# A change to a kernel

A Trainium2 kernel in raw Bass. Each change is traced through the code before it is run; then its result is given, and at the end why.

## The inputs

From the reference program:

~~~python
kernel_name = 'mk_hybrid_d1_jaxref_r4_432eb4'
~~~

The reference program's inputs, by name, type and shape:

~~~text
L0_attn_a_x: float32 [16, 512, 256]
L0_attn_a_ln1_w: float32 [256]
L0_attn_a_ln1_b: float32 [256]
L0_attn_a_ln2_w: float32 [256]
L0_attn_a_ln2_b: float32 [256]
L0_attn_a_time_decay: float32 [256]
L0_attn_a_time_first: float32 [256]
L0_attn_a_time_mix_k: float32 [1, 1, 256]
L0_attn_a_time_mix_v: float32 [1, 1, 256]
L0_attn_a_time_mix_r: float32 [1, 1, 256]
L0_attn_a_w_key: float32 [256, 256]
L0_attn_a_w_value: float32 [256, 256]
L0_attn_a_w_recept: float32 [256, 256]
L0_attn_a_w_output: float32 [256, 256]
L0_attn_a_f_time_mix_k: float32 [1, 1, 256]
L0_attn_a_f_time_mix_r: float32 [1, 1, 256]
L0_attn_a_f_w_key: float32 [256, 1024]
L0_attn_a_f_w_recept: float32 [256, 256]
L0_attn_a_f_w_value: float32 [1024, 256]
L0_attn_b_conv_w: float32 [256, 1, 4]
L0_attn_b_conv_b: float32 [256]
L0_attn_b_W_r: float32 [256, 256]
L0_attn_b_b_r: float32 [256]
L0_attn_b_W_i: float32 [256, 256]
L0_attn_b_b_i: float32 [256]
L0_attn_b_log_a: float32 [256]
L0_attn_b_W_out: float32 [256, 256]
L0_attn_b_gamma: float32 [256]
L0_ffn_scores: float32 [1024, 8]
L0_ffn_expert_weights: float32 [1024, 2]
L0_ffn_expert_indices: int32 [1024, 2]
L0_ffn_w1: float32 [8, 256, 1024]
L0_ffn_w2: float32 [8, 1024, 256]
L0_ffn_bias: float32 [256]
~~~

## The kernel

This version passes the check below. Parts that the changes do not touch are left out, as marked.

~~~python
import concourse.bass as bass
from concourse import mybir
from collections import namedtuple
from contextlib import ExitStack
F32 = mybir.dt.float32
F32R = mybir.dt.float32r
I32 = mybir.dt.int32
ALU = mybir.AluOpType
ACT = mybir.ActivationFunctionType
B, T, D = 16, 512, 256
P = 128
DC = D // P
TC = T // P
FF = 1024
FC = FF // P
E, TOPK = 8, 2
NB = 2
NTOK = NB * T
NASG = NTOK * TOPK
NCH = NTOK // P
NT = NASG // P + E - 1
SEGS = NASG // P
EPS = 1e-5
EPS_RMS = 1e-6
LOGIT_CAP = 40.0
TINY = 2.0 ** -60
LOG_TERMS = range(15, 1, -2)
LOG_STEPS = 6 + len(LOG_TERMS) - 1 + 4
VECS = ["ln1_w", "ln1_b", "ln2_w", "ln2_b", "decay", "first", "mix_k", "mix_v", "mix_r", "fmix_k", "fmix_r",
        "conv_b", "b_r", "b_i", "log_a", "conv0", "conv1", "conv2", "conv3"]
COL = {name: DC * n for n, name in enumerate(VECS)}
ORDER = [2, 3, 4, 5, 6, 0, 1, 7, 8, 9, 10, 11, 12, 13, 14, 15]
REC_TURN = [4, 5, 6, 7, 8, 9, 10, 10, 11, 12, 12, 13, 14, 15, 16, 16]
DOUBLE = 10
TAIL = 16
TURNS = range(-1, TAIL + 1)
# ... lines 37 to 42 stand in the diff
HAT_IN_MIDDLE = 14
HI_OF_MIXES = (9, 10, 12)
HI_OF_RECS = (5, 6, 7, 9, 10)
SQUARES = (5, 6, 7, 8, 9, 10, 14, 15)
ROWS_MID = (0, 1)
SWAPPED = ((8, 12), (10, 13), (11, 14))
RING = ["k0", "k1", "v0", "v1", "r0", "r1", "f0", "f1", "f2", "f3", "f4", "gr0", "gr1", "gi0", "gi1", "f5", "f6", "f7"]
PLACES = {3: "bcd", 4: "abcd", 5: "abcd", 6: "abcd", 7: "abcd", 8: "abcd",
          11: "bcd", 12: "bcd", 13: "bcd", 14: "axbcd", 15: "axbcd", 16: "abcd"}
TILE_AT = {key: n for n, key in enumerate((i, place) for i in TURNS for place in PLACES.get(i, ""))}
assert len(TILE_AT) == 2 * NT
TURN_OF = {n: i for (i, _), n in TILE_AT.items()}
NORM_TURN = [3, 10]
EARLY = [i for i in TURNS if i < REC_TURN[0] and i not in PLACES]
RecBufs = namedtuple("RecBufs", "xc cv cv_parts rg ig aa om hs fo")
class Steps:
    def __init__(self, sem, names, runs):
        self.sem, self.names, self.runs = sem, names, runs
    def count(self, run, name):
        return run * len(self.names) + self.names.index(name) + 1
def await_step(eng, steps, run, name):
    if run < 0:
        return
    eng.wait_ge(steps.sem, steps.count(min(run, steps.runs - 1), name))
def numbered(name, n):
    return [f"{name}{k}" for k in range(n)]
def mixes(i):
    return 0 <= i < B
# ... lines 71 to 80 left out
def hybrid_kernel(nc, x, vecs, bias_row, gamma_row, w_key, w_value, w_recept, w_output, f_w_key, f_w_recept,
                  f_w_value, w_r_t, w_i_t, w_out_t, expert_weights, expert_indices, w1, w2, out):
    ctx = ExitStack()
    with ctx:
        def sb(name, shape, dt=F32):
            return ctx.enter_context(nc.sbuf_tensor(name, shape, dt))
        def sem(name):
            return ctx.enter_context(nc.semaphore(name))
# ... lines 89 to 100 left out
        gamma = sb("gamma", [P, D])
        bias = sb("bias", [P, D])
        wk = sb("wk", [P, DC, D])
        wv = sb("wv", [P, DC, D])
        wr = sb("wr", [P, DC, D])
        wo = sb("wo", [P, DC, D])
        fwk = [sb(f"fwk_{part}", [P, DC, FF], F32R) for part in ("hi", "lo")]
        fwr = sb("fwr", [P, DC, D])
        fwv = sb("fwv", [P, FC, D])
        gw = [sb(f"gw_{part}", [P, 2, DC, D], F32R) for part in ("hi", "lo")]
        gwo = sb("gwo", [P, DC, D])
        xf = sb("xf", [P, NCH, D])
        rows_ring = sb("rows_ring", [P, NX, TC, D])
        y = sb("y", [P, TC, D])
        z = y
        xhat = [sb(f"xhat{n}", [P, TC, D]) for n in range(2)]
# ... lines 117 to 137 left out
        dec = sb("dec", [P, 2, DC, T])
        diff = dec[:, 0]
        num = dec[:, 0]
        xfk_whole = dec[:, 1]
        dv = dec[:, 1]
        mixed = dec[:, 1]
        xfk_hi = sb("xfk_hi", [P, DC, T], F32R)
        hid = sb("hid", [P, NHID, T])
        sf = sb("sf", [P, TC, D])
        with nc.sbuf_tensor("lead", [P, place_of_a], F32), \
             nc.sbuf_tensor("parts", [P, 3, DC, T], F32R) as parts:
            cv_parts1 = [parts[:, 0], parts[:, 1]]
            xfk = [xfk_hi, parts[:, 2]]
        space = sb("space", [P, place_of_a + 3 * DC * T])
        def recurrence_set(whole, cv_parts):
            xc = carved(whole, 0, DC, T + 3)
            cv, rg, ig, aa, om = (carved(whole, DC * (T + 3) + n * DC * T, DC, T) for n in range(5))
            fo = rg.rearrange("p a (b n) -> p (a b) n", n=D)
            return RecBufs(xc, cv, cv_parts, rg, ig, aa, om, rg, fo)
        rec_sets = [recurrence_set(space, cv_parts1), recurrence_set(timely, cv_parts2)]
        fwk_whole = space[:, 0:DC * FF].rearrange("p (c n) -> p c n", c=DC)
        gw_whole = space[:, DC * FF:DC * FF + 2 * DC * D].rearrange("p (g c n) -> p g c n", g=2, c=DC)
        ssq = sb("ssq", [P, TC])
        msq = sb("msq", [P, TC])
        rms = sb("rms", [P, TC])
        square = sb("square", [P, D])
        ew = sb("ew", [P, DC * FF + FC * D])
# ... lines 165 to 171 stand in the diff
        xst = sb("xst", [P, DC, P])
        ys = sb("ys", [P, D])
        choice_w = sb("choice_w", [P, NCH, TOPK])
# ... lines 175 to 181 stand in the diff
            return ew[0:rows, note_at[0] - n:note_at[0]]
        choice_i = note(NCH, P * TOPK).bitcast(I32)
        choice_f = note(NCH, P * TOPK).rearrange("c (k p) -> c k p", k=TOPK)
        spread = [note(NCH, P) for k in range(TOPK)]
        onehot, rank = note(P, P), note(P, P)
        segs_before, segs_all, experts_before, experts_upto = (note(P, P) for _ in range(4))
        tile_no, past = note(P, NT), note(P, NT)
        ones, share = note(P, 1), note(P, 1)
        expert_at, ntiles, ends, starts = (note(P, 1) for _ in range(4))
        ntiles_i = note(P, 2).bitcast(I32)
        psum = ctx.enter_context(nc.psum_tensor("psum", [P, 8, T], F32))
        bank_t = psum[:, 0:DC, :]
        rows_t = psum[:, 0:2, :].rearrange("p a (b n) -> p (a b) n", n=D)
        ring = {name: psum[:, 2 + n % 3, :] for n, name in enumerate(RING)}
        rows4 = psum[:, 5:7, :].rearrange("p a (b n) -> p (a b) n", n=D)
        bank_e = psum[:, 7, :]
        token_table = nc.dram_tensor("token_table", (NT * P, 1), I32, kind="Internal").ap()
        xf_rows = nc.dram_tensor("xf_rows", (NTOK, D), F32, kind="Internal").ap()
        ys_rows = nc.dram_tensor("ys_rows", (NT * P, D), F32, kind="Internal").ap()
        x_loaded = [sem(f"x_loaded{n}") for n in range(2)]
        passed = sem("passed")
        consts_loaded = sem("consts_loaded")
        consts_made = sem("consts_made")
        cols_made = sem("cols_made")
        split_his = sem("split_his")
        split_los = sem("split_los")
        kvr_loaded = sem("kvr_loaded")
# ... lines 209 to 248 left out
        zsum = steps("zsum", ["z"], B)
        mix2 = steps("mix2", ["d"] + numbered("k", DC) + numbered("r", DC), B)
        mix2_hi = steps("mix2_hi", ["hi"], B)
        mix2_lo = steps("mix2_lo", ["lo"], B)
        fk = steps("fk", numbered("f", FC), B)
        relu = steps("relu", numbered("f", FC), B)
        sq = steps("sq", numbered("f", FC), B)
        fr = steps("fr", ["f"], B)
        fr_out = steps("fr_out", ["s"], B)
        fv = steps("fv", numbered("f", FC), B)
        comb = steps("comb", ["a", "g", "x"], B)
        conv = steps("conv", [f"c{j}{c}" for j in (2, 1, 0) for c in range(DC)], B)
        conv_hi = steps("conv_hi", ["hi"], B)
        conv_lo = steps("conv_lo", ["lo"], B)
        gates = steps("gates", numbered("r", DC) + numbered("i", DC), B)
        gates_out = steps("gates_out", numbered("r", DC) + numbered("i", DC) + ["w"], B)
        decays_made = steps("decays_made", numbered("a", DC), B)
        root = steps("root", ["ln", "sc"], B)
        gin = steps("gin", ["in"], B)
        gin_b = steps("gin_b", ["b"], B)
        rec_na = steps("rec_na", ["na"], B - len(SQUARES))
        squares = steps("squares", numbered("q", DC), len(SQUARES))
        rec_om = steps("rec_om", ["om"], B)
        rec = steps("rec", ["h0", "h1"], B)
        rproj = steps("rproj", ["o"], B)
        sumsq = steps("sumsq", numbered("s", TC), B)
        fin = steps("fin", ["ms"] + numbered("f", TC), B)
        fin_pow = steps("fin_pow", ["p"], B - 1)
# ... lines 277 to 283 stand in the diff
        table_zeroed = sem("table_zeroed")
        table_written = sem("table_written")
        table_loaded = sem("table_loaded")
        lnf = steps("lnf", numbered("st", NCH) + numbered("ag", NCH) + ["neg", "v0"], 2)
        experts_rstd = sem("experts_rstd")
        experts_hat = steps("experts_hat", numbered("h", NCH), 2)
        xf_stored = sem("xf_stored")
        w1_loaded = sem("w1_loaded")
        w2_loaded = sem("w2_loaded")
        gathered = [sem(f"gathered{n}") for n in range(2)]
        xs_t = sem("xs_t")
        xst_ready = sem("xst_ready")
        up = steps("up", ["a", "b"], 2 * NT)
        gelu = steps("gelu", ["a", "b"], 2 * NT)
# ... lines 298 to 304 stand in the diff
        def wide(ap, n):
            return ap[:].unsqueeze(1).to_broadcast([P, n, D])
        def col(name, c):
            return vec[:, COL[name] + c:COL[name] + c + 1]
        def rows_of(b):
            return xf[:, TC * b:TC * (b + 1), :] if b < NB else rows_ring[:, (b - NB) % NX]
        def load_turn(b):
            return max(b - 2, REC_TURN[ORDER.index(b - NX)] + 1 if NB + NX <= b < B else 0)
        def without_experts(p):
            return sum(b >= NB for b in ORDER[:p + 1]) - 1
        def await_apart(eng, semaphore, value):
            eng.wait_ge(semaphore, value)
            eng.sem_inc(passed, 1)
        @block.sync
        def _(sp):
            def load_x(b):
                if b >= NB + NX:
                    n = without_experts(ORDER.index(b - NX))
                    sp.wait_ge(out_stored[n % 3], 16 * (n // 3 + 1))
                await_step(sp, ln1, b - 2, f"st{TC - 1}")
                sp.dma_start(rows_of(b), x[b].rearrange("(c p) d -> p c d", p=P)).then_inc(x_loaded[b % 2], 16)
            def load_weight(dst, src, loaded):
                sp.dma_start(dst, src.rearrange("(c p) n -> p c n", p=P)).then_inc(loaded, 16)
            load_x(0)
            sp.dma_start(vec[:], vecs).then_inc(consts_loaded, 16)
            sp.dma_start(choice_i, expert_indices.rearrange("(c p) k -> c (p k)", p=P)).then_inc(idx_loaded, 16)
            for dst, src in ((wk, w_key), (wv, w_value), (wr, w_recept)):
                load_weight(dst[:], src, kvr_loaded)
# ... lines 333 to 337 left out
            sp.dma_start(bias[:], bias_row.partition_broadcast(P)).then_inc(weights_loaded, 16)
            sp.dma_start(gamma[:], gamma_row.partition_broadcast(P)).then_inc(weights_loaded, 16)
            sp.dma_start(choice_w[:], expert_weights.rearrange("(c p) k -> p c k", p=P)).then_inc(weights_loaded, 16)
            sp.wait_ge(consts_made, 5)
            sp.dma_start(token_table.rearrange("(p t) a -> p (t a)", p=P),
                         xs[0][:, 0:NT].bitcast(I32)).then_inc(table_zeroed, 16)
            def load_expert(n):
                if n % NT == 0:
                    sp.wait_ge(xf_stored, 16 * (n // NT + 1))
                e = sp.value_load(table[0:1, n % NT:n % NT + 1], min_val=0, max_val=E - 1)
                if n:
                    await_step(sp, up, n - 1, "b")
                sp.dma_start(ew1, w1[bass.DynSlice(e, 1)].rearrange("a (c p) n -> p (a c) n", p=P)).then_inc(w1_loaded, 16)
                if n:
                    sp.wait_ge(tiles_done, n)
                sp.dma_start(ew2, w2[bass.DynSlice(e, 1)].rearrange("a (c p) n -> p (a c) n", p=P)).then_inc(w2_loaded, 16)
            def normalised_out(f):
                if f == 0:
                    sp.wait_ge(table_written, 16 * NCH * TOPK)
                    sp.dma_start(token_of_slot[:], token_table.rearrange("(t p) a -> p (t a)", p=P),
                                 allow_slow_non_contiguous=True).then_inc(table_loaded, 16)
                await_step(sp, experts_hat, f, f"h{NCH - 1}")
                sp.dma_start(xf_rows.rearrange("(c p) d -> p c d", p=P), xfn).then_inc(xf_stored, 16)
            def store(p):
                sp.wait_ge(res.sem, res.count(p, "o"))
                sp.dma_start(out[ORDER[p]].rearrange("(c p) d -> p c d", p=P), rows_of(ORDER[p]))\
                    .then_inc(out_stored[without_experts(p) % 3], 16)
            def load_next(i, place):
                n = TILE_AT.get((i, place))
                if n is not None and n + 1 < 2 * NT and (n + 1) % NT:
                    load_expert(n + 1)
            def turn(i):
                late = [p for p in LATE if REC_TURN[p] + 1 == i]
                for b in range(2, B):
                    if i == load_turn(b) and b - NX not in [ORDER[p] for p in late]:
                        load_x(b)
                if i in NORM_TURN:
                    normalised_out(NORM_TURN.index(i))
                    if NORM_TURN.index(i) == 0:
                        sp.wait_ge(route.sem, route.count(0, "tab"))
                    load_expert(NORM_TURN.index(i) * NT)
                for place in "axbcd":
                    load_next(i, place)
                    for p in late if place == "b" else []:
                        store(p)
                        if i == load_turn(ORDER[p] + NX):
                            load_x(ORDER[p] + NX)
                for p in range(B):
                    if REC_TURN[p] == i < TAIL - 1 and p not in LATE and ORDER[p] >= NB:
                        store(p)
            def tail():
                for place in "abc":
                    load_next(TAIL, place)
                for p in (13, 14, 15):
                    store(p)
            load_x(1)
            for i in range(0, TAIL):
                turn(i)
            tail()
            for b in range(NB):
                for c in range(0, TC, 2):
# ... lines 399 to 404 stand in the diff
        @block.gpsimd
        def _(pool):
            pool.memset(ident[:], 0.0).then_inc(consts_made, 1)
            pool.memset(xs[0][:], 0.0).then_inc(consts_made, 1)
            pool.memset(half_neg[:], -0.5).then_inc(consts_made, 1)
            pool.memset(half[:], 0.5).then_inc(consts_made, 1)
            pool.iota(token_id[:], pattern=[[P, NCH]], base=0, channel_multiplier=1).then_inc(consts_made, 1)
            pool.wait_ge(consts_made, 5)
            pool.affine_select(out=ident[:], in_=ident[:], compare_op=ALU.not_equal, fill=1.0, base=0,
                               pattern=[[-1, P]], channel_multiplier=1).then_inc(consts_made, 1)
            pool.memset(euler[:], 2.718281828459045).then_inc(consts_made, 1)
            pool.wait_ge(consts_made, 7)
            def decay_power():
                pool.wait_ge(log_steps, 1)
                pool.tensor_tensor(la[0][:], euler[:], la[3][:], ALU.pow).then_inc(exp_made, 1)
            def routing_masks():
                def by_expert(mask):
                    return mask.rearrange("q (e s) -> q e s", s=SEGS)
                for k in range(TOPK):
                    pool.memset(spread[k], 0.0).then_inc(masks_made, 1)
                pool.memset(segs_before, 1.0).then_inc(masks_made, 1)
                pool.memset(segs_all, 1.0).then_inc(masks_made, 1)
                pool.memset(experts_before, float(P // SEGS)).then_inc(masks_made, 1)
                pool.memset(experts_upto, 1.0 / SEGS).then_inc(masks_made, 1)
                pool.memset(ones, 1.0).then_inc(masks_made, 1)
                pool.memset(share, 1.0 / SEGS).then_inc(masks_made, 1)
                pool.iota(tile_no, pattern=[[1, NT]], base=0, channel_multiplier=0,
                          allow_small_or_imprecise_dtypes=True).then_inc(masks_made, 1)
                pool.wait_ge(masks_made, 9)
                for k in range(TOPK):
                    pool.affine_select(out=by_expert(spread[k]), in_=by_expert(spread[k]), compare_op=ALU.not_equal,
                                       fill=float(P), base=k * NCH, pattern=[[0, E], [-1, SEGS]],
# ... lines 437 to 454 left out
            def scale_rows(dst, src, n, col0, st):
                for c in range(dst.shape[1]):
                    pool.tensor_scalar(dst[:, c, :], src[:, c, :], negmean[n][:, c:c + 1],
                                       rstd[n][:, col0 + c:col0 + c + 1], ALU.add, ALU.mult).then_inc(st.sem, 1)
            def norm1(b):
# ... lines 460 to 467 left out
                await_apart(pool, hat1.sem, hat1.count(b, "pow"))
                scale_rows(xhat[0], rows_of(b), 0, TC, hat1)
            def keep1(b):
# ... lines 471 to 475 left out
                await_apart(pool, hat1.sem, hat1.count(b, "keep"))
                scale_rows(y, rows_of(b), 0, 0, keep_y)
                if b >= NB:
                    pool.wait_ge(keep_y.sem, keep_y.count(b, f"y{TC - 1}"))
                    pool.tensor_tensor(rows_of(b), rows_of(b), wide(bias, TC), ALU.add).then_inc(plus_bias.sem, 1)
            def norm2(b):
# ... lines 482 to 487 left out
                await_apart(pool, hat2.sem, hat2.count(b, "pow"))
                scale_rows(xhat[1], z, 1, 0, hat2)
            def keep2(b):
                pool.wait_ge(zsum.sem, zsum.count(b, "z"))
                await_step(pool, plus_bias, b - NB, "b")
                pool.tensor_tensor(rows_of(b), rows_of(b), z[:], ALU.add).then_inc(plus_z.sem, 1)
            def norm3(p):
# ... lines 495 to 502 left out
                else:
                    pool.wait_ge(tiles_done, NT)
                    await_step(pool, tr_rec, previous(p, hat_of), "t")
                await_apart(pool, hat3.sem, hat3.count(p, "pow"))
                scale_rows(rec_hat[hat_of(p)], rows_of(ORDER[p]), 2, 0, hat3)
            def keep3(p):
                if ORDER[p] >= NB:
                    pool.wait_ge(hat3.sem, hat3.count(p, f"h{TC - 1}"))
                    pool.tensor_tensor(rows_of(ORDER[p]), rows_of(ORDER[p]), wide(bias, TC), ALU.add)\
                        .then_inc(plus_bias2.sem, 1)
            def gated_input(p):
# ... lines 514 to 516 left out
                pool.tensor_tensor(s.ig[:], s.ig[:], s.cv[:], ALU.mult).then_inc(gin.sem, 1)
            def scaled_input(p):
# ... lines 519 to 521 left out
                pool.tensor_tensor(s.ig[:], s.ig[:], s.om[:], ALU.mult).then_inc(gin_b.sem, 1)
            def mean_power(p):
                pool.wait_ge(fin.sem, fin.count(p, "ms"))
                power(rms[:], msq[:], fin_pow.sem)
            def residual(p):
                pool.wait_ge(fin.sem, fin.count(p, f"f{TC - 1}"))
                await_step(pool, plus_bias2, without_experts(p), "b")
                pool.wait_ge(hat3.sem, hat3.count(p, f"h{TC - 1}"))
                pool.tensor_tensor(rows_of(ORDER[p]), rows_of(ORDER[p]), rec_sets[set_of(p)].fo, ALU.add).then_inc(res.sem, 1)
            def scatter_tokens():
                pool.wait_ge(route.sem, route.count(0, "slot"))
                pool.wait_ge(table_zeroed, 16)
                for c in range(NCH):
                    for k in range(TOPK):
                        n = k * NCH + c
                        pool.indirect_dma_start(
                            out=token_table, out_offset=bass.IndirectOffsetOnAxis(ap=slot_i[:, n:n + 1], axis=0),
                            in_=token_id[:, c:c + 1], in_offset=None).then_inc(table_written, 16)
            def norm_power(f):
                await_step(pool, lnf, f, "v0")
                pool.tensor_tensor(rstd[3][:, 0:NCH], varis[3][:, 0:NCH], half_neg[:, 0:NCH], ALU.pow).then_inc(experts_rstd, 1)
            def gather(n):
                if n >= 2 * NT:
                    return
                if n % NT == 0:
                    pool.wait_ge(table_loaded, 16)
                    pool.wait_ge(xf_stored, 16 * (n // NT + 1))
                if n >= 2:
                    pool.wait_ge(xs_t, n - 1)
                t = n % NT
                pool.indirect_dma_start(out=xs[n % 2][:], out_offset=None, in_=xf_rows,
# ... lines 553 to 565 stand in the diff
                    gather(n + 2)
            def turn(i):
                p = only_rec(i)
                next_gather(i, "a")
                if p is not None:
                    keep3(p)
                if i == NORM_TURN[0]:
                    gather(0)
                    gather(1)
                if mixes(i + 1):
                    norm1(i + 1)
                if i < 0:
                    decay_power()
                    routing_masks()
                if i == 2:
                    scatter_tokens()
                next_gather(i, "x")
                next_gather(i, "b")
                if p is not None:
                    gated_input(p)
                next_gather(i, "c")
                if p is not None:
                    scaled_input(p)
                if mixes(i):
                    norm2(i)
                    keep2(i)
                next_gather(i, "d")
                if i + 1 in REC_TURN and i + 1 != MERGE_TURN:
# ... lines 594 to 618 left out
            def double_turn(i, p, q):
# ... lines 620 to 628 left out
                gather(NT)
                gather(NT + 1)
# ... lines 631 to 691 left out
        def _(act):
# ... lines 693 to 815 left out
            def tile_columns(n):
# ... lines 817 to 819 left out
                nc.scalar.activation(xst[:].rearrange("p a n -> p (a n)"), bank_e[:, 0:D], ACT.Copy).then_inc(xst_ready, 1)
            def gelu_of(n, half_no):
                if n == NT:
                    await_step(act, tr_rec, HAT_IN_HIDDEN[-1], "t")
                await_step(act, up, n, "ab"[half_no])
                nc.scalar.activation(hidt[:, 4 * half_no:4 * half_no + 4, :].rearrange("p j n -> p (j n)"), bank_e,
                                     ACT.Gelu).then_inc(gelu.sem, 1)
            def rows_back(n):
                t = n % NT
                act.wait_ge(tiles_done, n + 1)
                if n:
                    act.wait_ge(y_stored, 16 * n)
                nc.scalar.activation(ys[:], bank_e[:, 0:D], ACT.Copy).then_inc(y_out, 1)
                act.wait_ge(y_out, n + 1)
                act.dma_start(ys_rows[t * P:(t + 1) * P, :], ys[:]).then_inc(y_stored, 16)
# ... lines 835 to 1246 left out
        def _(pe):
# ... lines 1248 to 1346 left out
            def tile_in(n):
# ... lines 1348 to 1350 left out
                for c in range(DC):
                    last = nc.tensor.transpose(bank_e[:, c * P:(c + 1) * P], xs[n % 2][:, c * P:(c + 1) * P], ident[:])
                last.then_inc(xs_t, 1)
            def tile_up(n, half_no):
# ... lines 1355 to 1359 left out
                for j in range(4):
                    for c in range(DC):
                        at = (4 * half_no + j) * P
                        last = nc.tensor.matmul(bank_e[:, j * P:(j + 1) * P], ew1[:, c, at:at + P], xst[:, c, :],
                                                start=c == 0, stop=c == DC - 1)
                last.then_inc(up.sem, 1)
            def tile_down(n):
                await_step(pe, gelu, n, "b")
                pe.wait_ge(w2_loaded, 16 * (n + 1))
                for j in range(FC):
                    last = nc.tensor.matmul(bank_e[:, 0:D], hidt[:, j, :], ew2[:, j, :], start=j == 0, stop=j == FC - 1)
                last.then_inc(tiles_done, 1)
            def routing_spread():
                pe.wait_ge(masks_made, 17)
                pe.wait_ge(route.sem, route.count(0, "idx"))
                for k in range(TOPK):
                    nc.tensor.matmul(bank_e[:, 0:P], spread[k], choice_f[:, k, :], start=k == 0, stop=k == TOPK - 1)
                nc.tensor.matmul(bank_e[:, P:P + 1], experts_before, ones, start=True, stop=True).then_inc(route_pe.sem, 1)
            def routing_counts():
                pe.wait_ge(route.sem, route.count(0, "rank"))
                nc.tensor.matmul(bank_e[:, P + 1:P + 2], segs_all, rank[:, P - 1:P], start=True, stop=True)\
                    .then_inc(route_pe.sem, 1)
            def routing_products():
                pe.wait_ge(route.sem, route.count(0, "ni"))
                nc.tensor.matmul(bank_e[:, P + 2:P + 3], segs_before, rank[:, P - 1:P], start=True, stop=False)
                nc.tensor.matmul(bank_e[:, P + 2:P + 3], experts_before, ntiles, start=False, stop=True)
                nc.tensor.matmul(bank_e[:, P + 3:P + 4], experts_upto, ntiles, start=True, stop=True).then_inc(route_pe.sem, 1)
            def slot_products():
                pe.wait_ge(route.sem, route.count(0, "pos"))
                for e in range(E):
                    last = nc.tensor.matmul(bank_e[:, 16:16 + SEGS], rank, ident[:, e * SEGS:(e + 1) * SEGS],
# ... lines 1391 to 1396 stand in the diff
                now, next_, channel = mixes(i), mixes(i + 1), mixes(i - 1)
                a, x, b, c, d = (TILE_AT.get((i, place)) for place in "axbcd")
                if a is not None:
                    tile_in(a)
                if i - 1 not in EARLY:
                    value_columns(i)
                if a is not None:
                    tile_up(a, 0)
                if i - 1 not in EARLY:
                    recept_columns(i)
                if a is not None:
                    tile_up(a, 1)
                freed(ev2, i - 1, "e1")
                freed(fin, last_rec(i - 1), f"f{TC - 1}")
                if p is not None:
                    transposes_rec(p)
                channel_key(i - 1, 0)
                channel_key(i - 1, 1)
                if a is not None:
                    tile_down(a)
                if x is not None:
                    tile_in(x)
                if p is not None:
                    freed(ev3, p, "c1")
                if p is None:
                    freed(ev2, i - 1, "e1")
                receptances(i - 1)
                if x is not None:
# ... lines 1425 to 1757 left out
        def _(dve):
# ... lines 1759 to 1764 left out
            def exponent():
                dve.wait_ge(consts_loaded, 16)
                step(nc.vector.scalar_tensor_tensor(t, x_, -1.0, x_, ALU.mult, ALU.min))
            def log_of_sigmoid():
                dve.wait_ge(exp_made, 1)
                step(nc.vector.tensor_scalar(t, s_, 2.0, None, ALU.add))
                step(nc.vector.reciprocal(t, t))
                step(nc.vector.tensor_tensor(s_, s_, t, ALU.mult))
                step(nc.vector.tensor_tensor(s2, s_, s_, ALU.mult))
                step(nc.vector.tensor_scalar(q, s2, 1.0 / LOG_TERMS[0], None, ALU.mult))
                for n in LOG_TERMS[1:]:
                    step(nc.vector.scalar_tensor_tensor(q, q, 1.0 / n, s2, ALU.add, ALU.mult))
                step(nc.vector.scalar_tensor_tensor(q, q, 1.0, s_, ALU.add, ALU.mult))
                step(nc.vector.tensor_scalar(t, x_, 0.0, 4.0, ALU.min, ALU.mult))
                step(nc.vector.scalar_tensor_tensor(log_a4[:], q, -8.0, t, ALU.mult, ALU.add))
                step(nc.vector.tensor_scalar(log_a8[:], log_a4[:], 2.0, None, ALU.mult))
# ... lines 1781 to 1784 left out
            def norm_stats(src, n, st, run, chunks, first=0):
                for c in range(first, chunks):
                    nc.vector.bn_stats(stats[n][:, c, :], src[:, c, :]).then_inc(st.sem, 1)
                await_apart(dve, st.sem, st.count(run, f"st{chunks - 1}"))
# ... lines 1789 to 1791 left out
                nc.vector.tensor_scalar(negmean[n][:, 0:chunks], moments[n][:, 0:chunks, 0], -1.0, None, ALU.mult)\
                    .then_inc(st.sem, 1)
                nc.vector.tensor_scalar(varis[n][:, 0:chunks], moments[n][:, 0:chunks, 1], EPS, None, ALU.add)\
                    .then_inc(st.sem, 1)
            def stats_in(b):
# ... lines 1797 to 1800 left out
                nc.vector.tensor_scalar(varis[0][:, TC:2 * TC], moments[0][:, 0:TC, 1], 1.0 + EPS, EPS * EPS,
                                        ALU.mult, ALU.add).then_inc(ln1.sem, 1)
            def mixed_part(st, dst, m):
                for c in range(DC):
                    nc.vector.scalar_tensor_tensor(dst[:, c, :], diff[:, c, :], col(m, c), xn[:, c, 0:T],
                                                   ALU.mult, ALU.add).then_inc(st.sem, 1)
# ... lines 1807 to 1853 left out
            def weights_ahead(b):
                for c in range(DC):
                    dve.wait_ge(kvr_out.sem, kvr_out.count(b, f"k{c}"))
                    nc.vector.tensor_tensor_scan(top[:, c, 1:T + 1], decay[:, c:c + 1].to_broadcast([P, T]), kc[:, c, :],
                                                 -1e30, ALU.add, ALU.max).then_inc(tops.sem, 1)
            def weights_now(b):
                was = top[:, :, 0:T]
                dve.wait_ge(kvr.sem, kvr.count(b, "r1"))
                for c in range(DC):
                    dve.wait_ge(tops.sem, tops.count(b, f"m{c}"))
                    nc.vector.scalar_tensor_tensor(g[:, c, :], kc[:, c, :], col("first", c), was[:, c, :],
                                                   ALU.add, ALU.subtract).then_inc(weight_now.sem, 1)
                dve.wait_ge(weight_now.sem, weight_now.count(b, "q1"))
                nc.vector.tensor_scalar(g[:], g[:], LOGIT_CAP, None, ALU.min).then_inc(weight_now.sem, 1)
            def weights_decayed(b):
# ... lines 1869 to 1872 left out
                for c in range(DC):
                    nc.vector.scalar_tensor_tensor(dec[:, 0, c, :], was[:, c, :], decay[:, c:c + 1], top[:, c, 1:T + 1],
                                                   ALU.add, ALU.subtract).then_inc(decays_in.sem, 1)
                await_step(dve, mix2_lo, b - 1, "lo")
                nc.vector.tensor_tensor(dec[:, 1], kc[:], top[:, :, 1:T + 1], ALU.subtract).then_inc(decays_in.sem, 1)
            def beta_sums(b):
                dve.wait_ge(decays_out.sem, decays_out.count(b, "dec"))
                for c in range(DC):
                    nc.vector.tensor_tensor_scan(beta[:, c, 1:T + 1], dec[:, 0, c, :], dec[:, 1, c, :], 0.0,
                                                 ALU.mult, ALU.add).then_inc(betas.sem, 1)
            def decayed_values(b):
# ... lines 1884 to 1886 left out
                nc.vector.tensor_tensor(dv, dec[:, 1], vc[:], ALU.mult).then_inc(decayed.sem, 1)
            def weighted_values(b):
                dve.wait_ge(weight_made.sem, weight_made.count(b, "g"))
                dve.wait_ge(decayed.sem, decayed.count(b, "dv"))
                nc.vector.tensor_tensor(gv[:], g[:], vc[:], ALU.mult).then_inc(weighted.sem, 1)
            def alpha_sums(b):
                dve.wait_ge(decayed.sem, decayed.count(b, "dv"))
                for c in range(DC):
                    nc.vector.tensor_tensor_scan(alpha[:, c, 1:T + 1], dec[:, 0, c, :], dv[:, c, :], 0.0,
                                                 ALU.mult, ALU.add).then_inc(alphas.sem, 1)
            def numerators(b):
                dve.wait_ge(alphas.sem, alphas.count(b, "a1"))
                dve.wait_ge(weighted.sem, weighted.count(b, "gv"))
                nc.vector.tensor_tensor(num, alpha[:, :, 0:T], gv[:], ALU.add).then_inc(numerator.sem, 1)
            def denominators(b):
                dve.wait_ge(betas.sem, betas.count(b, "b1"))
                dve.wait_ge(weight_made.sem, weight_made.count(b, "g"))
                nc.vector.tensor_tensor(den[:], beta[:, :, 0:T], g[:], ALU.add).then_inc(denominator.sem, 1)
            def gated(b):
                dve.wait_ge(inverse_made.sem, inverse_made.count(b, "inv"))
                dve.wait_ge(kvr_out.sem, kvr_out.count(b, "r1"))
                nc.vector.scalar_tensor_tensor(den[:], sr[:], 1.0, den[:], ALU.add, ALU.mult).then_inc(mixture.sem, 1)
                dve.wait_ge(mixture.sem, mixture.count(b, "gate"))
                dve.wait_ge(numerator.sem, numerator.count(b, "num"))
                nc.vector.tensor_tensor(mixed, den[:], num, ALU.mult).then_inc(mixture.sem, 1)
            def residual_mid(b):
                dve.wait_ge(proj.sem, proj.count(b, "o"))
                dve.wait_ge(keep_y.sem, keep_y.count(b, f"y{TC - 1}"))
                nc.vector.tensor_tensor(z[:], rows_t, y[:], ALU.add).then_inc(zsum.sem, 1)
# ... lines 1916 to 1919 left out
            def gated_values(b):
                dve.wait_ge(fr_out.sem, fr_out.count(b, "s"))
                dve.wait_ge(fv.sem, fv.count(b, f"f{FC - 1}"))
                for part in (slice(0, TC // 2), slice(TC // 2, TC)):
                    nc.vector.scalar_tensor_tensor(sf[:, part, :], sf[:, part, :], 1.0, rows4[:, part, :],
                                                   ALU.add, ALU.mult).then_inc(comb.sem, 1)
            def combine(b):
                dve.wait_ge(comb.sem, comb.count(b, "g"))
                dve.wait_ge(plus_z.sem, plus_z.count(b, "z"))
                nc.vector.tensor_tensor(rows_of(b), sf[:], rows_of(b), ALU.add).then_inc(comb.sem, 1)
            def rows_scaled(dst, src, n, col0, st, run):
                dve.wait_ge(st.sem, st.count(run, "pow"))
                for c in range(TC):
                    nc.vector.tensor_scalar(dst[:, c, :], src[:, c, :], negmean[n][:, c:c + 1],
                                            rstd[n][:, col0 + c:col0 + c + 1], ALU.add, ALU.mult).then_inc(st.sem, 1)
# ... lines 1935 to 1939 left out
            def third_stats(p):
                b = ORDER[p]
                if b < NB:
                    dve.wait_ge(merged.sem, merged.count(0, f"q{TC * (b + 1) - 1}"))
# ... lines 1944 to 1947 left out
            def taps(p):
                s = rec_sets[set_of(p)]
                dve.wait_ge(ev3.sem, ev3.count(p, "c1"))
                for j in (2, 1, 0):
                    for c in range(DC):
                        if j < 2:
                            dve.wait_ge(conv.sem, conv.count(p, f"c{j + 1}{c}"))
                        nc.vector.scalar_tensor_tensor(s.cv[:, c, :], s.xc[:, c, j:j + T], col(f"conv{j}", c), s.cv[:, c, :],
                                                       ALU.mult, ALU.add).then_inc(conv.sem, 1)
# ... lines 1957 to 1964 left out
            def scales(p):
# ... lines 1966 to 1968 left out
                else:
                    run = len([q for q in range(p) if q not in SQUARES])
                    dve.wait_ge(decays_made.sem, decays_made.count(p, "a1"))
                    nc.vector.tensor_tensor(s.om[:], s.aa[:], s.aa[:], ALU.mult).then_inc(rec_na.sem, 1)
                    dve.wait_ge(rec_na.sem, rec_na.count(run, "na"))
                nc.vector.tensor_scalar(s.om[:], s.om[:], -1.0, -TINY, ALU.add, ALU.min).then_inc(rec_om.sem, 1)
            def recur(p):
# ... lines 1976 to 1978 left out
                for c in range(DC):
                    nc.vector.tensor_tensor_scan(s.hs[:, c, :], s.aa[:, c, :], s.ig[:, c, :], 0.0, ALU.mult, ALU.add)\
                        .then_inc(rec.sem, 1)
            def mean_square(p):
                dve.wait_ge(sumsq.sem, sumsq.count(p, f"s{TC - 1}"))
                nc.vector.tensor_scalar(msq[:], ssq[:], 1.0 / D, EPS_RMS, ALU.mult, ALU.add).then_inc(fin.sem, 1)
            def finish(p):
# ... lines 1986 to 1991 left out
                for c in range(TC):
                    nc.vector.scalar_tensor_tensor(s.fo[:, c, :], rows_t[:, c, :], rms[:, c:c + 1], gamma[:],
                                                   ALU.mult, ALU.mult).then_inc(fin.sem, 1)
            def route_first():
                dve.wait_ge(idx_loaded, 16)
                nc.vector.tensor_copy(choice_f, choice_i.rearrange("c (p k) -> c k p", k=TOPK)).then_inc(route.sem, 1)
            def route_ranks():
                dve.wait_ge(route_pe.sem, route_pe.count(0, "spread"))
                nc.vector.tensor_copy(expert_at, bank_e[:, P:P + 1]).then_inc(route.sem, 1)
                dve.wait_ge(route.sem, route.count(0, "expert"))
                nc.vector.tensor_scalar(onehot, bank_e[:, 0:P], expert_at, None, ALU.is_equal).then_inc(route.sem, 1)
                dve.wait_ge(route.sem, route.count(0, "one"))
                nc.vector.tensor_tensor_scan(rank, ones.to_broadcast([P, P]), onehot, 0.0, ALU.mult, ALU.add)\
                    .then_inc(route.sem, 1)
            def route_counts():
                dve.wait_ge(route_pe.sem, route_pe.count(0, "counts"))
                nc.vector.tensor_scalar(ntiles_i[:, 0:1], bank_e[:, P + 1:P + 2], float(P - 1), None, ALU.add)\
                    .then_inc(route.sem, 1)
                dve.wait_ge(route.sem, route.count(0, "n"))
                nc.vector.tensor_scalar(ntiles_i[:, 1:2], ntiles_i[:, 0:1], P.bit_length() - 1, None,
                                        ALU.logical_shift_right).then_inc(route.sem, 1)
                dve.wait_ge(route.sem, route.count(0, "nf"))
                nc.vector.tensor_copy(ntiles, ntiles_i[:, 1:2]).then_inc(route.sem, 1)
            def route_second():
                dve.wait_ge(route_pe.sem, route_pe.count(0, "ends"))
                nc.vector.tensor_scalar(starts, bank_e[:, P + 2:P + 3], -1.0, None, ALU.add).then_inc(route.sem, 1)
                nc.vector.tensor_copy(ends, bank_e[:, P + 3:P + 4]).then_inc(route.sem, 1)
                dve.wait_ge(route.sem, route.count(0, "end"))
                nc.vector.scalar_tensor_tensor(rank, rank, starts, onehot, ALU.add, ALU.mult).then_inc(route.sem, 1)
                nc.vector.tensor_scalar(past, tile_no, ends, None, ALU.is_ge).then_inc(route.sem, 1)
            def route_third():
                dve.wait_ge(route_pe.sem, route_pe.count(0, "experts"))
# ... lines 2024 to 2029 stand in the diff
                else:
                    await_step(dve, comb, 0, "x")
                for c in range(TC):
                    nc.vector.bn_stats(stats[3][:, c, :], xf[:, c, :]).then_inc(lnf.sem, 1)
            def experts_norm(f):
                if f:
                    await_step(dve, res, ORDER.index(NB - 1), "o")
                else:
                    await_step(dve, comb, NB - 1, "x")
                norm_stats(xf, 3, lnf, f, NCH, TC)
            def experts_rows(f):
                dve.wait_ge(experts_rstd, f + 1)
                for c in range(NCH):
                    nc.vector.tensor_scalar(xfn[:, c, :], xf[:, c, :], negmean[3][:, c:c + 1], rstd[3][:, c:c + 1],
                                            ALU.add, ALU.mult).then_inc(experts_hat.sem, 1)
            def merge_bias(f):
                for c in range(NCH):
                    await_step(dve, experts_hat, f, f"h{c}")
# ... lines 2048 to 2059 stand in the diff
                nc.vector.tensor_tensor(lo[:], whole, hi[:].bitcast(F32), ALU.subtract).then_inc(split_los, 1)
            def early_turn(i):
                now, channel = mixes(i), mixes(i - 1)
                if i < 0:
                    stats_in(0)
                    dve.wait_ge(vec_made, 3)
                    exponent()
                    rows_in()
                    log_of_sigmoid()
                    route_first()
                if i == 1:
                    route_counts()
                if channel:
                    second_differences(i - 1)
                    channel_mix_key(i - 1)
                    channel_mix_high(i - 1)
                    channel_mix_receptance(i - 1)
                    channel_mix_low(i - 1)
                if now:
                    weights_now(i)
                    weights_decayed(i)
                    stats_in(i + 1)
                    beta_sums(i)
                    decayed_values(i)
                    weighted_values(i)
                    alpha_sums(i)
                    denominators(i)
                    numerators(i)
# ... lines 2088 to 2316 left out
            def gated_input(p):
# ... lines 2318 to 2320 left out
                nc.vector.tensor_tensor(s.ig[:], s.ig[:], s.cv[:], ALU.mult).then_inc(gin.sem, 1)
            def scaled_input(p):
# ... lines 2323 to 2325 left out
                nc.vector.tensor_tensor(s.ig[:], s.ig[:], s.om[:], ALU.mult).then_inc(gin_b.sem, 1)
            def residual(p):
                dve.wait_ge(fin.sem, fin.count(p, f"f{TC - 1}"))
                await_step(dve, plus_bias2, without_experts(p), "b")
                nc.vector.tensor_tensor(rows_of(ORDER[p]), rows_of(ORDER[p]), rec_sets[set_of(p)].fo, ALU.add)\
# ... lines 2331 to 2380 left out
def kernel(**inputs):
# ... lines 2382 to 2394 left out
    packed = np.concatenate([v.reshape(2, 128).T for v in vectors], axis=1)
# ... lines 2396 to 2407 left out
    out = nc.dram_tensor("out", (B, T, D), F32, kind="ExternalOutput").ap()
# ... lines 2409 to 2411 left out
~~~

## The check

Each version is built for the chip and then run in the instruction-level simulator with its race detector on. The run must end, and the outputs must be finite and agree with the reference within bounds. A version can fail by a data race, a semaphore race, a deadlock, NaN or inf, wrong values, a read of memory that it has not written, or a refusal by the build. The simulator fills memory that was never written with NaN and refuses most reads of bytes that still belong to an earlier tile. The race detector takes semaphore waits and drains, with what follows from them, as order. Queue order serves between TensorE's matmuls and transposes, except in the row-tile case below; on another engine it does not order a compute instruction's write after an earlier compute instruction's read, whatever the distance. It also counts as data races, when nothing orders them, two engines on one PSUM bank and 32-partition quadrant, reads included; two matmuls from different row tiles of one tiling mode into one bank and quadrant; and two Pool instructions in which different Q7 cores both read or both write the same 16 partitions, the cores being counted from each operand's start partition. A wait on an engine's compute instruction covers its earlier compute instructions. Most reads of SBUF or PSUM bytes last written under another tensor's name are refused, padding included.

## Change 1, to the kernel above

~~~diff
--- before.py
+++ after.py
@@ -37,6 +37,7 @@
 MERGE_TURN = 9
 LATE = (7, 10)
 NX = 6
+NPICK = 4
 NHID = 3
 SECOND_SET = (14,)
 HAT_IN_HIDDEN = (5, 7)
@@ -165,7 +166,7 @@
         ew1 = ew[:, 0:DC * FF].rearrange("p (c n) -> p c n", c=DC)
         ew2 = ew[:, DC * FF:].rearrange("p (c n) -> p c n", c=FC)
         xfn = ew[:, 0:NCH * D].rearrange("p (c n) -> p c n", n=D)
-        picked = ew[:].rearrange("p (c k n) -> p c k n", c=NCH, k=TOPK)
+        picked = sb("picked", [P, NPICK, D])
         hidt = sb("hidt", [P, FC, P])
         rec_hat = [xhat[0], xhat[1], hidt[:].rearrange("p (c a) n -> p c (a n)", c=TC)]
         xs = [sb(f"xs{n}", [P, D]) for n in range(2)]
@@ -175,7 +176,7 @@
         slot_i = sb("slot_i", [P, NCH * TOPK], I32)
         token_id = sb("token_id", [P, NCH], I32)
         token_of_slot = sb("token_of_slot", [P, NT], I32)
-        table = sb("table", [1, NT], I32)
+        table = sb("table", [1, NT + 2], I32)
         note_at = [DC * FF]
         def note(rows, n):
             note_at[0] += n
@@ -277,7 +278,7 @@
         res = steps("res", ["o"], B)
         last_pow = steps("last_pow", ["ln", "p"], 1)
         route = steps("route", ["idx", "expert", "one", "rank", "n", "nf", "ni", "start", "end", "pos", "past", "tab",
-                                "slot"], 1)
+                                "slot", "used0", "used1"], 1)
         route_pe = steps("route_pe", ["spread", "counts", "ends", "slots", "experts"], 1)
         masks_made = sem("masks_made")
         idx_loaded = sem("idx_loaded")
@@ -298,7 +299,7 @@
         tiles_done = sem("tiles_done")
         y_out = sem("y_out")
         y_stored = sem("y_stored")
-        picks = [sem(f"picks{c}") for c in range(NCH)]
+        picks = [sem(f"picks{n}") for n in range(NPICK)]
         biased = steps("biased", numbered("b", NCH), 2)
         merged = steps("merged", [f"{n}{c}" for c in range(NCH) for n in ("p", "q")], 2)
         block = ctx.enter_context(nc.Block())
@@ -399,6 +400,7 @@
                     await_step(sp, merged, 1, f"q{TC * b + c + 1}")
                     sp.dma_start(out[b, c * P:(c + 2) * P].rearrange("(c p) d -> p c d", p=P), rows_of(b)[:, c:c + 2])\
                         .then_inc(out_stored[(B - NB + b) % 3], 16)
+            sp.wait_ge(y_stored, 16 * 2 * NT)
             for n in range(3):
                 halves = sum((B - NB + b) % 3 == n for b in range(NB))
                 sp.wait_ge(out_stored[n], 16 * (len(range(n, B, 3)) + halves))
@@ -553,13 +555,21 @@
                                         in_offset=bass.IndirectOffsetOnAxis(ap=token_of_slot[:, t:t + 1], axis=0))\
                     .then_inc(gathered[n % 2], 16)
             def picking(f, b):
-                pool.wait_ge(y_stored, 16 * NT * (f + 1))
+                if b == 0:
+                    pool.wait_ge(route.sem, route.count(0, f"used{f}"))
+                    used = pool.value_load(table[0:1, NT + f:NT + f + 1], min_val=16 * (NT * f + NASG // P),
+                                           max_val=16 * NT * (f + 1))
+                    await_apart(pool, y_stored, used)
                 for c in range(TC * b, TC * (b + 1)):
                     for k in range(TOPK):
-                        n = k * NCH + c
+                        m = c * TOPK + k
+                        n = f * NCH * TOPK + m
+                        if n >= NPICK:
+                            pool.wait_ge(merged.sem, n - NPICK + 1)
                         pool.indirect_dma_start(
-                            out=picked[:, c, k, :], out_offset=None, in_=ys_rows,
-                            in_offset=bass.IndirectOffsetOnAxis(ap=slot_i[:, n:n + 1], axis=0)).then_inc(picks[c], 16)
+                            out=picked[:, n % NPICK], out_offset=None, in_=ys_rows,
+                            in_offset=bass.IndirectOffsetOnAxis(ap=slot_i[:, k * NCH + c:k * NCH + c + 1], axis=0))\
+                            .then_inc(picks[n % NPICK], 16)
             def next_gather(i, place):
                 n = TILE_AT.get((i, place))
                 if n is not None and n % NT + 2 < NT:
@@ -1391,6 +1401,7 @@
                                             start=e == 0, stop=e == E - 1)
                 last.then_inc(route_pe.sem, 1)
                 pe.wait_ge(route.sem, route.count(0, "past"))
+                nc.tensor.matmul(bank_e[0:1, 40 + NT:41 + NT], share, ntiles, start=True, stop=True)
                 nc.tensor.matmul(bank_e[0:1, 40:40 + NT], share, past, start=True, stop=True).then_inc(route_pe.sem, 1)
             def later_turn(i):
                 p = only_rec(i)
@@ -2024,6 +2035,9 @@
                 nc.vector.tensor_scalar(table[0:1, 0:NT], bank_e[0:1, 40:40 + NT], float(E - 1), None, ALU.min)\
                     .then_inc(route.sem, 1)
                 nc.vector.tensor_copy(slot_i[:], bank_e[:, 16:16 + NCH * TOPK]).then_inc(route.sem, 1)
+                for f in range(2):
+                    nc.vector.tensor_scalar(table[0:1, NT + f:NT + f + 1], bank_e[0:1, 40 + NT:41 + NT], 16.0,
+                                            float(16 * NT * f), ALU.mult, ALU.add).then_inc(route.sem, 1)
             def experts_norm_first(f):
                 if f:
                     await_step(dve, res, ORDER.index(0), "o")
@@ -2048,12 +2062,13 @@
                     nc.vector.tensor_tensor(xf[:, c, :], xf[:, c, :], bias[:], ALU.add).then_inc(biased.sem, 1)
             def merge(f, b):
                 for c in range(TC * b, TC * (b + 1)):
-                    dve.wait_ge(picks[c], 16 * TOPK * (f + 1))
                     await_step(dve, biased, f, f"b{c}")
                     for k in range(TOPK):
+                        n = (f * NCH + c) * TOPK + k
+                        dve.wait_ge(picks[n % NPICK], 16 * (n // NPICK + 1))
                         if k:
                             await_step(dve, merged, f, f"p{c}")
-                        nc.vector.scalar_tensor_tensor(xf[:, c, :], picked[:, c, k, :], choice_w[:, c, k:k + 1], xf[:, c, :],
+                        nc.vector.scalar_tensor_tensor(xf[:, c, :], picked[:, n % NPICK], choice_w[:, c, k:k + 1], xf[:, c, :],
                                                        ALU.mult, ALU.add).then_inc(merged.sem, 1)
             def split_weights(n, lo, whole, hi):
                 dve.wait_ge(split_his, n)
~~~

### Trace

1. Hunks in order.
   - `NPICK = 4` is new.
   - `picked` moves from a view of `ew` to its own `[P, 4, D]` tensor, 4096 bytes per partition.
   - `table` grows from 23 to 25 columns (NT = 2048/128 + 7 = 23).
   - `route` gains steps `used0` and `used1` at its end.
   - `picks` shrinks from 8 semaphores to 4.
   - SP waits `y_stored` >= 736 at the end.
   - `picking` loads its wait value from `table`, waits on `merged` and uses slot `n % NPICK`.
   - PE adds a one-column matmul to `bank_e` column 63.
   - DVE adds two `tensor_scalar` writes of `table` columns 23 and 24.
   - `merge` waits per pick and reads slot `n % 4`.

2. Is the tile total right? `share` is 1/16 on 128 partitions, and `ntiles` repeats each expert's count over its 16 segments. The product is the number of tiles used, between 16 and 23, exact in fp32. DVE writes 16·used for f = 0 and 16·used + 368 for f = 1. The `value_load` bounds are 256 to 368 and 624 to 736, so every possible total lies inside them.

3. Are the new PE operands live and legal? `ntiles` is written at route step "ni", before the "past" wait. `share` is covered by `masks_made`. The output `bank_e[0:1, 63:64]` has the same form as its neighbour at 40:63. Both are complete start-and-stop groups. The Trainium skill's PSUM page says that `first_mm` clears bits, not data, so column 63 survives the second matmul's start, as do finished columns 16:32. The second matmul increments `route_pe`; a wait on it covers the first, so DVE's read of column 63 is ordered. SP's expert load waits "tab", which comes after "experts", so the overwrite of these notes through `ew2` follows the matmul.

4. Do the late `bank_e` reads meet the next PE write? The reads for `used0` and `used1` now come after "slot". The next printed PE writer is `tile_in(0)`, whose waits are left out. The data it transposes comes from `gather(0)`, which waits `xf_stored`; SP issues that store after `experts_hat` h7 of f = 0. If `route_third` precedes `experts_rows(0)` on DVE, h7 covers both reads. Pool calls `scatter_tokens` in turn 2, before its `norm2(2)`, and that scatter needs "slot"; the norm turn is 3. The two new reads directly follow "slot", so this order is strongly indicated, though the DVE call site is left out.

5. Does `table` conflict? SP may read columns 0:23 after "tab" while DVE writes 23 and 24; these are disjoint bytes. Pool waits `used{f}` before each load. Older route counts are unchanged because both names are appended and the increments follow in the same order.

6. Does `y_stored` >= 16·used mean the needed tiles have landed? `rows_back(n)` waits `y_stored` >= 16n before it issues store n, so one store is in flight and no later store can fill the count. With used = 18, f = 0 waits 288, meaning tiles 0 to 17 are complete. With f = 1 the wait is 656, meaning 41 stores. Each chosen slot lies below used·128. Stores of tiles 18 to 22 may run beside the picks but touch other DRAM rows. The existing unordered scatters into disjoint rows of `token_table`, which only await their joint total, indicate that indirect accesses are judged by actual rows.

7. Slot reuse. Pick n waits `merged` >= n − 3. Pick 4 waits 1, after merge 0 read slot 0. Pick 16 (f = 1) waits 13, after merge 12. Pick 31 waits 28, after merge 27. `merged` increments once per (c, k), 16 per run, so the count is n + 1. DVE waits `picks[0]` at 16 for n = 0, 32 for n = 4 and 80 for n = 16; `picks[3]` reaches 128 for n = 31. Only one DMA per semaphore is in flight, because reissue waits on the merge that consumed it. No two increments can meet one wait.

8. Which order vanished with the `y_stored` wait for all NT tiles? Formerly merge 0 followed all 23 tiles. Now `experts_rows(1)` writes `xfn`, which is the `ew1` region, and could race PE's `tile_up(22)`. `norm3` prints `pool.wait_ge(tiles_done, NT)` in its hidden-buffer branch, and `HAT_IN_HIDDEN` = (5, 7). p = 5 is batch 0, which has to be finished before the second expert norm. DVE's `experts_rows(1)` waits `experts_rstd` 2, which Pool issues after that norm. So tile 22's reads of `ew1` are ordered through Pool. The same chain places `xf_rows` rewriting after gather 22 and `hidt` reuse after `tile_down(22)`.

9. Could second-pass stores overwrite `ys_rows` under first-pass picks? Tile 23 needs the second `xf_stored`, hence `experts_hat` of f = 1 and the results of both batches. `third_stats` for b = 1 waits merged q7 of run 0, and every merge has waited for its pick. That closes it. The stores of tiles 18 to 22 precede store 23 on ACT's own wait.

10. Does Pool's new blocking close a cycle? `picking(0, 0)` issues n = 0..3 and then needs merges 0..3, which depend on picks already issued and on DVE's own bias. `picking(0, 1)` at n = 12 needs `merged` 9, the first merge of `merge(0, 1)`. If Pool ran it before `norm3(5)` while DVE ran batch 0's recurrence before `merge(0, 1)`, both would stop. The call sites on both engines are left out; the printed lines show no such order. This stays open.

11. Space and the end. `picked` adds 4 KiB and `table` a few bytes; several allocations are left out, so no total can be formed. SP's last wait of 736 equals 46 stores times 16, all of which are issued. The register-valued `wait_ge` is new in the printed lines; the Trainium skill does not say how a builder treats it, and nothing printed refuses it.

12. Weighing. No printed line produces a fault. The riskiest new access is `experts_rows(1)` over `ew1`, closed by `pool.wait_ge(tiles_done, NT)`. Remaining doubts, in order, are a Pool and DVE cycle through the new `merged` waits, then space or the register wait at build. The expected result is a pass.

Verdict before the run: it passes the check (chance of passing: 66 in 100).

### Result

The version passed the check.

## Why change 1 passed

A near version failed with a semaphore race:

~~~text
SemaphoreRace: The program ends on core 0 but no engine of the core is ordered after these semaphore increments. Wait for each on core 0 before the program ends (a plain Pool drain also waits for Pool's own DMAs):
  semaphore $202 y_stored: Activation (I-4704) (incremented it to 736)
~~~

From that version to this one:

~~~diff
--- before.py
+++ after.py
@@ -401,4 +401,5 @@
                     sp.dma_start(out[b, c * P:(c + 2) * P].rearrange("(c p) d -> p c d", p=P), rows_of(b)[:, c:c + 2])\
                         .then_inc(out_stored[(B - NB + b) % 3], 16)
+            sp.wait_ge(y_stored, 16 * 2 * NT)
             for n in range(3):
                 halves = sum((B - NB + b) % 3 == n for b in range(NB))
~~~

The change replaces `pool.wait_ge(y_stored, 16 * NT * (f + 1))` with a wait on `used`, loaded from `table`. With NT = 23, the old second wait was 736, all 46 stores. The new one is 16·(23 + tiles used), anywhere from 624 to 736. The picks need no more: `rows_back(n)` waits `y_stored` >= 16n before it issues store n, so a count of 16·m means that the first m stores have landed.

When fewer than 23 tiles are used, the last stores of the second pass have no reader, and the very last one has no other printed waiter. The near version differs only by lacking `sp.wait_ge(y_stored, 16 * 2 * NT)`. Its message names exactly the missing order: Activation's increment of `y_stored` to 736 is unawaited at the program's end. The message therefore implies that the loaded wait was below 736 on that input. The rule, that some engine must be ordered after a DMA's increment such as this one before the program ends, comes from the message. The SP line waits for 16·46 = 736, which covers the last store, and the earlier ones through ACT's chain of waits.

Elsewhere, slot reuse is held by `pool.wait_ge(merged.sem, n - NPICK + 1)`, which makes pick 4 wait for the merge that read slot 0.

On a chip. No chip run of this version is shown, and a pass in the simulator leaves that open.

The trace in hindsight. The forecast was right. Step 6 gave the main reason, that 16·used covers every needed store. Step 11 recounted the SP wait (46·16 = 736) but only as reachable; it never said that dropping the full wait leaves the last increment unawaited, which is the near version's fault. Step 4 rested on the left-out DVE call site and `tile_in` waits, step 8 on the left-out condition of `norm3`, step 6 partly on a guess about how indirect rows are judged. The pass settles the open doubts in the checker: no cycle through the `merged` waits (step 10), and neither space nor the register-valued wait is refused (step 11).

To carry over. When a change narrows a semaphore wait to the increments whose data is needed, check which wait still covers the remaining increments before the program ends, and recount its value against every issued DMA.
